# A change to a kernel

A Trainium2 kernel in raw Bass for eight cores. Each change is traced through the code before it is run; then its result is given, and at the end why.

## The inputs

From the reference program:

~~~python
kernel_name = 'mk_decoder_preln_d1_seqx_r8_0b6122'
~~~

The reference program's inputs, by name, type and shape, before any split over the cores:

~~~text
x: float32 [4, 256, 128]
ctx_1024: float32 [4, 1601, 128]
L0_attn_P_q: float32 [16, 128, 64]
L0_attn_P_k: float32 [16, 128, 64]
L0_attn_P_v: float32 [16, 128, 64]
L0_attn_P_o: float32 [16, 128, 64]
L0_xattn_Wq: float32 [128, 1024]
L0_xattn_bq: float32 [1024]
L0_xattn_Wk: float32 [128, 1024]
L0_xattn_bk: float32 [1024]
L0_xattn_Wv: float32 [128, 1024]
L0_xattn_bv: float32 [1024]
L0_xattn_Wo: float32 [1024, 128]
L0_xattn_bo: float32 [128]
L0_xattn_ln_gamma: float32 [128]
L0_xattn_ln_beta: float32 [128]
L0_ffn_w_gate: int32 [384, 128]
L0_ffn_w_up: int32 [384, 128]
L0_ffn_w_down: int32 [128, 384]
~~~

## The kernel

This version passes the check below. Parts that the changes do not touch are left out, as marked.

~~~python
from contextlib import ExitStack
import concourse.bass as bass
from concourse import mybir
ALU = mybir.AluOpType
ACT = mybir.ActivationFunctionType
AX = mybir.AxisListType
F32 = mybir.dt.float32
F32R = mybir.dt.float32r
BF16 = mybir.dt.bfloat16
I32 = mybir.dt.int32
EPS = 1e-5
MASKED = -1e30
CORES = 8
P = 128
def decoder_layer(nc, x, mask, ctx_t, ctx_k, pq, pk, pv, po, wq, bq_t, wk_t, bk_t, wv_t, bv_t, wo, bo, gamma, beta,
                  w_gate_t, w_up_t, w_down_t, out):
    SQ, D = x.shape
    SK = ctx_t.shape[1]
    HV = pv.shape[1]
    DK = 64
    H = HV // DK
    NP = H // 2
    KT = -(-SK // P)
    KL = SK - (KT - 1) * P
    FT = KT - 1
    SKP = SK + SK % 2
    BANK = 512
    CUTS = (0, BANK, 2 * BANK, 2 * BANK + (SK - 2 * BANK) // 4 * 2, SK)
    CH = len(CUTS) - 1
    HID = w_gate_t.shape[1]
    HT = HID // P
    TEMP = 1.0 / float(DK) ** 0.5
    SHARP = float(DK) ** 0.5
    GROUPS = H // 4
    with ExitStack() as ctx:
        def sb(name, shape, dt=F32):
            return ctx.enter_context(nc.sbuf_tensor(name, shape, dt))
        def pb(name, shape):
            return ctx.enter_context(nc.psum_tensor(name, shape, F32))
        def sem(name):
            return ctx.enter_context(nc.semaphore(name))
        w_pq, w_pk, w_pv = sb("w_pq", [P, HV]), sb("w_pk", [P, HV]), sb("w_pv", [P, HV])
        w_po = sb("w_po", [P, NP, D])
        w_wq = sb("w_wq", [P, HV])
        w_wk = sb("w_wk", [P, NP, D])
        w_wv = sb("w_wv", [P, NP, D])
        w_wo = sb("w_wo", [P, NP, D])
# ... lines 48 to 51 left out
        mask_in = sb("mask_in", [P, SQ])
        ctx_raw = sb("ctx_raw", [P, SKP])
        keys_raw = sb("keys_raw", [P, KT, D])
        ident = sb("ident", [P, P])
        ident_b = sb("ident_b", [P, P], BF16)
# ... lines 57 to 63 stand in the diff
        bo_all = sb("bo_all", [P, D])
        w_vo = sb("w_vo", [P, H, D])
        gate_w, up_w = sb("gate_w", [P, HID]), sb("up_w", [P, HID])
        down_w = sb("down_w", [P, HT, D])
        ctx_hi, ctx_lo = sb("ctx_hi", [P, SKP], F32R), sb("ctx_lo", [P, SKP], F32R)
        keys_hi, keys_lo = sb("keys_hi", [P, KT, D], F32R), sb("keys_lo", [P, KT, D], F32R)
        x_in = sb("x_in", [P, 2, D])
        x1, x2 = sb("x1", [P, D]), sb("x2", [P, D])
        xn0, xn1, xn2 = sb("xn0", [P, 2, D]), sb("xn1", [P, D]), sb("xn2", [P, D])
# ... lines 73 to 82 stand in the diff
        mx, mx3, nb, ebias = sb("mx", [P, H, CH]), sb("mx3", [P, H]), sb("nb", [P, H]), sb("ebias", [P, H])
        spare = sb("spare", [P, 1])
        sums, sum1, rsum = sb("sums", [P, H, CH]), sb("sum1", [P, H]), sb("rsum", [P, H])
        probs = sb("probs", [P, 2, SK])
        pt_hi, pt_lo = sb("pt_hi", [P, 2, KT, 2, P], F32R), sb("pt_lo", [P, 2, KT, 2, P], F32R)
# ... lines 88 to 91 left out
            return room[:, start:start + NP * n].rearrange("p (c n) -> p c n", n=n)
        qs_hi, qs_lo = pairs_at(0, P), pairs_at(NP * P, P)
        ks_hi, ks_lo = pairs_at(2 * NP * P, SQ), pairs_at(2 * NP * P + NP * SQ, SQ)
# ... lines 95 to 103 stand in the diff
        ps_z, ps_y = ps_zy[:, 0, :], ps_zy[:, 1, :]
        x_got, mask_got = sem("x_got"), sem("mask_got")
        pq_got, pk_got, pv_got, po_got = sem("pq_got"), sem("pk_got"), sem("pv_got"), sem("po_got")
        wq_got, wk_got, wv_got, wo_got = sem("wq_got"), sem("wk_got"), sem("wv_got"), sem("wo_got")
        ctx_got, keys_got = sem("ctx_got"), sem("keys_got")
# ... lines 109 to 115 stand in the diff
        dve_step, pool_step = sem("dve_step"), sem("pool_step")
        var_done, rstd_done = sem("var_done"), sem("rstd_done")
        xn0_done, xt0_mm, warm_done, xt0_dve = sem("xn0_done"), sem("xt0_mm"), sem("warm_done"), sem("xt0_dve")
# ... lines 119 to 132 stand in the diff
        g1_done = sem("g1_done")
        t_mm, t_done = sem("t_mm"), sem("t_done")
        qf_mm, qfhi_done, qflo_done = sem("qf_mm"), sem("qfhi_done"), sem("qflo_done")
        s_mm, ebias_done, exp_done = sem("s_mm"), sem("ebias_done"), sem("exp_done")
        pt_mm, pthi_done, ptlo_done = sem("pt_mm"), sem("pthi_done"), sem("ptlo_done")
        av_mm, z_cp, zlast_cp, y_mm, y_added = (sem(n) for n in ("av_mm", "z_cp", "zlast_cp", "y_mm", "y_added"))
        gate_mm, up_mm, gate_done, hact_done, down_mm = (sem(n) for n in ("gate_mm", "up_mm", "gate_done", "hact_done",
                                                                           "down_mm"))
        fin_done, out_put = sem("fin_done"), sem("out_put")
        block = ctx.enter_context(nc.Block())
        QF_PARTS = [(0, 0, 1), (1, 0, 1), (0, 1, 3), (1, 1, 3), (0, 4, 4), (1, 4, 4)]
        def qf_bank(part):
            return ps_t[part][:, :] if part < 2 else ps_zy[:, part % 2, :]
        def qf_part(part):
            a, p0, n = QF_PARTS[part]
            src = qf_bank(part)[:, 0:n * P].rearrange("p (c n) -> p c n", n=P)
            heads = slice(2 * p0 + a, 2 * (p0 + n - 1) + a + 1, 2)
            return src, qf_hi[:, heads, :], qf_lo[:, heads, :]
        def qf_parts_for(h):
            return max(i + 1 for i, (a, p0, n) in enumerate(QF_PARTS) if a == h % 2 and p0 <= h // 2 < p0 + n)
# ... lines 153 to 172 stand in the diff
        def group_tiles(g):
            return range(4 * g, min(4 * g + 4, KT))
        def tile_keys(i):
            return P if i < FT else KL
        def turned_group(u, g):
            j, a, n = u // 2, u % 2, tile_keys(4 * g)
            tiles = slice(group_tiles(g).start, group_tiles(g).stop)
            src = ps_t[g % 2][0:n, 0:len(group_tiles(g)) * P].rearrange("p (i q) -> p i q", q=P)
            return src, pt_hi[0:n, j % 2, tiles, a, :], pt_lo[0:n, j % 2, tiles, a, :]
        def chunks_for(g):
            return min(c + 1 for c in range(CH) if CUTS[c + 1] >= min((4 * g + 4) * P, SK))
        @block.sync
        def _(sp):
            def load(s, dst, src):
                sp.dma_start(dst, src).then_inc(s, 16)
# ... lines 188 to 200 stand in the diff
            load(rows_got, gamma_all[:, :], gamma.partition_broadcast(P))
            load(rows_got, beta_all[:, :], beta.partition_broadcast(P))
            load(ffn_got, gate_int[:, :], w_gate_t)
            load(ffn_got, up_int[:, :], w_up_t)
            load(ffn_got, down_int[:, :, :], w_down_t.rearrange("(c p) d -> p c d", p=P))
# ... lines 206 to 209 left out
        def _(pool):
            steps = [0]
            def then(ins):
                steps[0] += 1
                ins.then_inc(pool_step, 1)
                pool.wait_ge(pool_step, steps[0])
# ... lines 216 to 219 left out
            then(pool.memset(nhalf[:, :], -0.5))
            then(pool.memset(ident[:, :], 0.0))
            pool.affine_select(out=ident[:, :], in_=ident[:, :], compare_op=ALU.not_equal, fill=1.0, base=0,
                               pattern=[[-1, P]], channel_multiplier=1).then_inc(ident_done, 1)
# ... lines 224 to 245 stand in the diff
                then(pool.tensor_copy(bq_heads[rows, a:a + 1], bq_c[rows, 0:1]))
# ... lines 247 to 270 stand in the diff
                                    ALU.mult))
            half = NP // 2
            while half:
                ins = pool.tensor_tensor(bv_wo[:, 0:half, :], bv_wo[:, 0:half, :], bv_wo[:, half:2 * half, :], ALU.add)
                half //= 2
                if half:
# ... lines 277 to 287 stand in the diff
                pool.tensor_scalar(scaled, whole, 1.0 / 127.0, None, ALU.mult).then_inc(ffn_scaled, 1)
                pool.wait_ge(ffn_scaled, k + 1)
            inverse_root(2)
            inverse_root(3)
        @block.tensor
        def _(pe):
            def fold_values(first, last):
                for p in range(first, last):
                    for a in range(2):
                        rows = slice(a * DK, (a + 1) * DK)
                        mm = pe.matmul(vo_bank(p // 4, a)[:, p % 4 * P:(p % 4 + 1) * P], w_wv[rows, p, :],
                                       w_wo[rows, p, :], start=True, stop=True)
                    mm.then_inc(fold_mm, 1)
            def value_bias(room):
                pe.wait_ge(bv_done, 1)
                pe.matmul(room, ones[:, :], bv_wo[:, 0, :], start=True, stop=True).then_inc(bo_mm, 1)
            def keep_warm(n, bank):
# ... lines 305 to 320 stand in the diff
            def self_q(n):
                for p in range(4 * n, 4 * n + 4):
                    mm = pe.matmul(ps_t[n][:, (p % 4) * P:(p % 4 + 1) * P], w_pq[:, p * P:(p + 1) * P], xt0[:, 0:P],
                                   start=True, stop=True)
                mm.then_inc(qs_mm, 1)
            def self_k(n):
                for p in range(2 * n, 2 * n + 2):
                    dst, cols = ps_s[:, n, (p % 2) * SQ:(p % 2 + 1) * SQ], slice(p * P, (p + 1) * P)
                    pe.matmul(dst, pk_hi[:, cols], xs_hi, start=True, stop=False)
                    pe.matmul(dst, pk_hi[:, cols], xs_lo, start=False, stop=False)
                    mm = pe.matmul(dst, pk_lo[:, cols], xs_hi, start=False, stop=True)
                mm.then_inc(ks_mm, 1)
            def logits(g):
                banks = logit_bank(g)
                for a in range(2):
                    mask_logits(banks[:, a])
                for j in range(2):
                    p = 2 * g + j
                    for q, k, last in ((qs_hi, ks_hi, False), (qs_hi, ks_lo, False), (qs_lo, ks_hi, j == 1)):
                        for a in range(2):
                            rows = slice(a * DK, (a + 1) * DK)
# ... lines 342 to 356 stand in the diff
            pe.wait_ge(xt0_dve, 1)
            self_q(0)
            self_q(1)
            pe.wait_ge(pkhi_done, 1)
            pe.wait_ge(xslo_done, 2)
            pe.wait_ge(pklo_done, 1)
            self_k(0)
# ... lines 364 to 417 stand in the diff
            for a in range(2):
# ... lines 419 to 431 stand in the diff
                                   start=True, stop=True)
                mm.then_inc(qc_mm, 1)
            def fold_queries(part):
                a, p0, n = QF_PARTS[part]
                rows = slice(a * DK, (a + 1) * DK)
                for j in range(n):
                    mm = pe.matmul(qf_bank(part)[:, j * P:(j + 1) * P], w_wk[rows, p0 + j, :], q_c[rows, p0 + j, :],
                                   start=True, stop=True)
                mm.then_inc(qf_mm, 1)
            def bk_share(first, last, bank):
                for p in range(first, last):
                    mm = pe.matmul(bank[:, 2 * (p - first):2 * (p - first) + 2], q_c[:, p, :], bk_heads[:, p, :],
                                   start=True, stop=True)
                mm.then_inc(t_mm, 1)
# ... lines 446 to 474 left out
            def weigh(j, first, last):
                if first == 0 < last:
                    pe.wait_ge(ptlo_done, TG * (2 * j + 2) - 1)
                    if j == 0:
                        pe.wait_ge(qflo_done, 5)
                        pe.wait_ge(t_done, 2)
                        pe.wait_ge(keys_split, 2)
                    else:
                        pe.wait_ge(z_cp, j)
                if first < last == AV_STEPS:
                    pe.wait_ge(ptlo_done, TG * (2 * j + 2))
                for s in range(first, last):
                    mm = context_sum(j, s, ps_z[:, 0:2 * P], s == 0, s == AV_STEPS - 1)
                    if s == AV_STEPS - 1:
# ... lines 489 to 495 stand in the diff
                                   start=True, stop=True)
                mm.then_inc(y_mm, 1)
            AV_STEPS = 3 * KT
# ... lines 499 to 505 stand in the diff
            cross_q(0, 4, ps_s[:, CH - 1, :])
            pe.wait_ge(ctx_split, 2)
            for c in FIRST_ORDER:
                if c == CH - 1:
# ... lines 510 to 512 left out
            bk_share(0, 4, ps_t[0][:, :])
            pe.wait_ge(vo_cp, 4)
# ... lines 515 to 518 left out
            for u in range(H):
# ... lines 520 to 523 left out
                if u + 1 < H:
# ... lines 525 to 537 left out
                        pe.wait_ge(qflo_done, 4)
                        fold_queries(4)
                    if u == 1:
# ... lines 541 to 554 stand in the diff
                        value_bias(ps_y[:, 0:P])
                    if u % 2 == 0 and u >= 4:
                        project(u // 2 - 2)
# ... lines 558 to 587 left out
            pe.transpose(ps_t[0][:, 0:P], xn2[:, :], ident[:, :]).then_inc(xt_mm, 1)
# ... lines 589 to 596 left out
            for c in range(HT):
                pe.wait_ge(hact_done, c + 1)
                mm = pe.matmul(ps_t[1][:, 0:P], h_act[:, c, :], down_w[:, c, :], start=(c == 0), stop=(c == HT - 1))
            mm.then_inc(down_mm, 1)
        @block.scalar
        def _(act):
            def copy_vo(first, last, a):
                bank = vo_bank(first // 4, a)
# ... lines 605 to 616 stand in the diff
                cols = slice(k * HV // 2, (k + 1) * HV // 2)
                act.activation(pk_hi[:, cols], w_pk[:, cols], ACT.Copy).then_inc(pkhi_done, 1)
            def round_q(n):
                act.wait_ge(qs_mm, n + 1)
                act.activation(qs_hi[:, 4 * n:4 * n + 4, :], ps_t[n][:, :].rearrange("p (c n) -> p c n", n=P),
                               ACT.Copy, scale=SHARP).then_inc(qshi_done, 1)
            def round_k(n):
# ... lines 624 to 676 stand in the diff
            def cross_bias(p, src):
                act.activation(q_c[:, p, :], src, ACT.Identity, bias=bq_c[:, p:p + 1]).then_inc(qc_act, 1)
            def round_queries(part):
                act.wait_ge(qf_mm, part + 1)
                src, hi, _lo = qf_part(part)
                if part < 2:
                    act.activation(hi, src, ACT.Identity, bias=kq_bias[:, part:part + 1]).then_inc(qfhi_done, 1)
                else:
                    act.activation(hi, src, ACT.Copy).then_inc(qfhi_done, 1)
            act.wait_ge(wqk_cp, 1)
            round_queries(0)
            round_queries(1)
            act.wait_ge(qc_mm, 1)
# ... lines 690 to 701 stand in the diff
                    act.wait_ge(ebias_done, u + 1)
                    if u >= 2:
                        act.wait_ge(pt_mm, TG * (u - 1))
                w = chunk_width(c)
                act.activation(probs[:, u % 2, CUTS[c]:CUTS[c + 1]], ps_s[:, c, 0:w], ACT.Exp,
                               bias=ebias[:, u:u + 1], scale=TEMP,
                               accum_out=sums[:, u, c:c + 1]).then_inc(exp_done, 1)
            def round_turned(u, g):
# ... lines 710 to 713 left out
                src, hi, _lo = turned_group(u, g)
                act.activation(hi, src, ACT.Copy).then_inc(pthi_done, 1)
            def copy_z(j):
# ... lines 717 to 719 left out
                act.activation(z_sb[:, j % 2, :, :], ps_z[:, 0:2 * P].rearrange("p (a n) -> p a n", a=2),
                               ACT.Copy).then_inc(z_cp, 1)
            exps(0, 0)
            round_queries(3)
            for u in range(H):
# ... lines 725 to 733 left out
                if u == 0:
                    round_queries(4)
# ... lines 736 to 745 stand in the diff
            copy_z(NP - 2)
            act.wait_ge(spare_done, 2)
            act.activation(spare[:, :], spare[:, :], ACT.Silu).then_inc(spare_done, 1)
            for c in range(HT):
                act.wait_ge(gate_mm, c + 1)
                act.activation(h_gate[:, c, :], ps_s[:, c, 0:P], ACT.Silu).then_inc(gate_done, 1)
        @block.vector
        def _(dve):
            steps = [0]
            def mark(ins):
                steps[0] += 1
                ins.then_inc(dve_step, 1)
                return steps[0]
            def then(ins):
                dve.wait_ge(dve_step, mark(ins))
            def moments(tiles):
                told = [mark(dve.bn_stats(stats[:, t, :], src)) for t, src in enumerate(tiles)]
                for t in range(len(tiles)):
                    dve.wait_ge(dve_step, told[t])
# ... lines 765 to 781 left out
            dve.tensor_tensor(xs_lo[:, P:SQ], ps_s[:, 2, 0:P], xs_hi[:, P:SQ].bitcast(F32),
                              ALU.subtract).then_inc(xslo_done, 1)
            dve.wait_ge(xt0_dve, 1)
            dve.wait_ge(xshi_done, 2)
            dve.tensor_tensor(xs_lo[:, 0:P], xt0[:, :], xs_hi[:, 0:P].bitcast(F32), ALU.subtract).then_inc(xslo_done, 1)
            dve.wait_ge(pkhi_done, 1)
            dve.tensor_tensor(pk_lo[:, 0:HV // 2], w_pk[:, 0:HV // 2], pk_hi[:, 0:HV // 2].bitcast(F32),
                              ALU.subtract).then_inc(pklo_done, 1)
            def rest_q(n):
                dve.wait_ge(qshi_done, n + 1)
                dve.scalar_tensor_tensor(out=qs_lo[:, 4 * n:4 * n + 4, :],
                                         in0=ps_t[n][:, :].rearrange("p (c n) -> p c n", n=P), scalar=SHARP,
                                         in1=qs_hi[:, 4 * n:4 * n + 4, :].bitcast(F32), op0=ALU.mult,
                                         op1=ALU.subtract).then_inc(qslo_done, 1)
            def rest_k(n):
                dve.wait_ge(kshi_done, n + 1)
                dve.tensor_tensor(ks_lo[:, 2 * n:2 * n + 2, :], ps_s[:, n, :].rearrange("p (c n) -> p c n", n=SQ),
                                  ks_hi[:, 2 * n:2 * n + 2, :].bitcast(F32), ALU.subtract).then_inc(kslo_done, 1)
            def maxima_self(g, a):
# ... lines 801 to 806 stand in the diff
            rest_k(1)
            maxima_self(0, 0)
# ... lines 809 to 860 stand in the diff
            normalise(1, [x1[:, :]], [xn1[:, :]], xn_done)
            def start_sums():
                dve.wait_ge(bo_mm, 1)
                dve.wait_ge(rows_got, 48)
                dve.tensor_tensor(bo_all[:, :], ps_y[:, 0:P], bo_row[:, :], ALU.add).then_inc(bo_done, 1)
                dve.wait_ge(xn_done, 1)
                dve.tensor_tensor(xb[:, :], x1[:, :], beta_all[:, :], ALU.add)
                dve.wait_ge(bo_done, 1)
                dve.tensor_tensor(y[:, :], bo_all[:, :], xn1[:, :], ALU.add).then_inc(y_added, 1)
            dve.wait_ge(xt_mm, 1)
            dve.tensor_copy(xt1[:, :], ps_t[0][:, 0:P]).then_inc(xt_cp, 1)
            def query_rest(part):
                src, hi, lo = qf_part(part)
                dve.wait_ge(qfhi_done, part + 1)
                if part < 2:
                    dve.scalar_tensor_tensor(out=lo, in0=src, scalar=kq_bias[:, part:part + 1], in1=hi.bitcast(F32),
                                             op0=ALU.add, op1=ALU.subtract).then_inc(qflo_done, 1)
                else:
                    dve.tensor_tensor(lo, src, hi.bitcast(F32), ALU.subtract).then_inc(qflo_done, 1)
            def copy_share(k, first, last, bank):
# ... lines 881 to 884 left out
                dve.tensor_scalar(t_bk8[:, heads], share, TEMP, None, ALU.mult).then_inc(t_done, 1)
            def maximum(u, c):
                dve.wait_ge(s_mm, CH * u + (FIRST_ORDER.index(c) if u == 0 else c) + 1)
# ... lines 888 to 890 left out
            def exp_bias(u):
                third = mark(maximum(u, CH - 2 if u > 0 else FIRST_ORDER[CH - 2]))
                maximum(u, CH - 1)
                dve.wait_ge(dve_step, third)
                if u == 8:
                    dve.wait_ge(t_done, 2)
                three = mark(first_maxima(u))
                if u == 0:
# ... lines 899 to 908 stand in the diff
                if g == 0 and a == 0 and j >= 2:
                    dve.wait_ge(av_mm, j - 1)
                src, hi, lo = turned_group(u, g)
                dve.tensor_tensor(lo, src, hi.bitcast(F32), ALU.subtract).then_inc(ptlo_done, 1)
            def sum_weights(j):
                dve.wait_ge(exp_done, CH * (2 * j + 2))
                heads = slice(2 * j, 2 * j + 2)
                return dve.tensor_reduce(sum1[:, heads], sums[:, heads, :], AX.X, ALU.add)
            def inverse_weights(j):
                heads = slice(2 * j, 2 * j + 2)
# ... lines 919 to 1005 left out
    rows = x.shape[1] // 2
# ... lines 1007 to 1010 left out
    heads = a["L0_attn_P_q"].shape[0]
# ... lines 1012 to 1033 left out
    for core in range(CORES):
# ... lines 1035 to 1055 left out
~~~

## The check

Each version is built for the chip and then run in the instruction-level simulator with its race detector on. The run must end, and the outputs must be finite and agree with the reference within bounds. A version can fail by a data race, a semaphore race, a deadlock, NaN or inf, wrong values, a read of memory that it has not written, or a refusal by the build. The simulator fills memory that was never written with NaN and refuses most reads of bytes that still belong to an earlier tile.

## Change 1, to the kernel above

~~~diff
--- before.py
+++ after.py
@@ -57,7 +57,6 @@
         mask_b = sb("mask_b", [P, 2, SQ], BF16)
         warm = sb("warm", [P, P], BF16)
         nhalf = sb("nhalf", [P, 2])
-        head_ones = sb("head_ones", [P, 2])
         bk_heads, bq_heads = sb("bk_heads", [P, NP, 2]), sb("bq_heads", [P, 2])
         wq_turned, w_qk, kq_bias = sb("wq_turned", [P, P]), sb("w_qk", [P, 2, P]), sb("kq_bias", [P, 2])
         bv_wo, ones = sb("bv_wo", [P, NP, D]), sb("ones", [P, P])
@@ -73,10 +72,9 @@
         xt0, xt1, xt2 = sb("xt0", [P, P]), sb("xt1", [P, P]), sb("xt2", [P, P])
         stats, mv, var, rstd = sb("stats", [P, 2, 6]), sb("mv", [P, 2, 2]), sb("var", [P, 2]), sb("rstd", [P, 2])
         y, fin = sb("y", [P, D]), sb("fin", [P, D])
-        qs_own, ks_own = sb("qs_own", [P, NP, P]), sb("ks_own", [P, NP, P])
         nmx, sums_s, rsum_s = sb("nmx", [P, H]), sb("sums_s", [P, H]), sb("rsum_s", [P, H])
         xb = sb("xb", [P, D])
-        gap, e_diag, w_diag = sb("gap", [P, H]), sb("e_diag", [P, H]), sb("w_diag", [P, H])
+        e_diag, e_pick = sb("e_diag", [P, H]), sb("e_pick", [P, 2, P])
         q_c = sb("q_c", [P, NP, P])
         qf_hi, qf_lo = sb("qf_hi", [P, H, P], F32R), sb("qf_lo", [P, H, P], F32R)
         t_bk, t_bk8 = sb("t_bk", [P, H]), sb("t_bk8", [P, H])
@@ -95,9 +93,9 @@
         room_lo = pt_lo[:, :, :, :, :].rearrange("p r i a n -> p (r i a n)")
         pk_hi, pk_lo = (room_lo[:, k * HV:(k + 1) * HV] for k in range(2))
         xs_hi, xs_lo = (room_lo[:, 2 * HV + k * SQ:2 * HV + (k + 1) * SQ] for k in range(2))
-        qk_prod = probs[:, 1, 0:HV].rearrange("p (c n) -> p c n", c=NP)
         o_self = probs[:, 0, 0:HV]
         o_self_t = probs[:, 1, 0:HV].rearrange("p (c n) -> p c n", c=NP)
+        e_self = [probs[:, i // 2, HV + i % 2 * SQ:HV + (i % 2 + 1) * SQ] for i in range(4)]
         ps_s = pb("ps_s", [P, 4, 512])
         ps_t = [pb("ps_t0", [P, 512]), pb("ps_t1", [P, 512])]
         ps_zy = pb("ps_zy", [P, 2, 512])
@@ -109,7 +107,7 @@
         bias_got, rows_got, ffn_got = sem("bias_got"), sem("rows_got"), sem("ffn_got")
         ident_done, identb_done = sem("ident_done"), sem("identb_done")
         mask_done = sem("mask_done")
-        ones_done, pad_done, bk_done, bv_done = sem("ones_done"), sem("pad_done"), sem("bk_done"), sem("bv_done")
+        pad_done, bk_done, bv_done = sem("pad_done"), sem("bk_done"), sem("bv_done")
         ctxhi_done, ctx_split, keyshi_done, keys_split = (sem(n) for n in ("ctxhi_done", "ctx_split", "keyshi_done",
                                                                             "keys_split"))
         ffn_scaled, spare_done = sem("ffn_scaled"), sem("spare_done")
@@ -119,14 +117,11 @@
         xn_done, xt_mm, xt_cp = sem("xn_done"), sem("xt_mm"), sem("xt_cp")
         qs_mm, ks_mm, qshi_done, qslo_done, kshi_done, kslo_done = (sem(n) for n in ("qs_mm", "ks_mm", "qshi_done",
                                                                                      "qslo_done", "kshi_done", "kslo_done"))
-        qsown_done, ksown_done = sem("qsown_done"), sem("ksown_done")
         pkhi_done, pklo_done, pklo_pool = sem("pkhi_done"), sem("pklo_done"), sem("pklo_pool")
         xshi_done, xslo_done = sem("xshi_done"), sem("xslo_done")
-        prod_done, logit_mm, nmax_done, es_done = sem("prod_done"), sem("logit_mm"), sem("nmax_done"), sem("es_done")
-        diag_mm, gap_done, ediag_done = sem("diag_mm"), sem("gap_done"), sem("ediag_done")
-        vs_mm, os_done, ot_mm, ot_cp, ot_cp_dve, ys_mm, x1_done = (sem(n) for n in ("vs_mm", "os_done", "ot_mm", "ot_cp",
-                                                                                     "ot_cp_dve", "ys_mm", "x1_done"))
-        fold_last = sem("fold_last")
+        logit_mm, nmax_done, es_done, picked = sem("logit_mm"), sem("nmax_done"), sem("es_done"), sem("picked")
+        vs_mm, os_done, ot_mm, ot_cp, ys_mm, x1_done = (sem(n) for n in ("vs_mm", "os_done", "ot_mm", "ot_cp", "ys_mm",
+                                                                         "x1_done"))
         wqt_mm, wqt_cp, wqk_mm, wqk_cp = sem("wqt_mm"), sem("wqt_cp"), sem("wqk_mm"), sem("wqk_cp")
         fold_mm, vo_cp, bo_mm, bo_done = sem("fold_mm"), sem("vo_cp"), sem("bo_mm"), sem("bo_done")
         qc_mm, qc_act, qc_dve = sem("qc_mm"), sem("qc_act"), sem("qc_dve")
@@ -153,20 +148,21 @@
         def logit_bank(g):
             banks = (ps_zy[:, :, :], ps_s[:, 0:2, :], ps_s[:, 2:4, :], ps_zy[:, :, :])[g]
             return banks.rearrange("p a (j n) -> p a j n", j=2)
-        def turned_bank(g):
-            return (ps_s[:, 2, :], ps_s[:, 3, :], ps_t[0][:, :], ps_zy[:, 0, :])[g]
+        def turned(first, n=1):
+            bank = (ps_s[:, 0, :], ps_s[:, 1, :], ps_s[:, 3, :], ps_t[first % 2][:, :])[first // 2]
+            col = first % 2 * P
+            return bank[:, col:col + n * P]
         def up_bank(c):
             return (ps_s[:, 3, :], ps_z, ps_y)[c]
         def vo_bank(n, a):
-            return (ps_s[:, 1 + a, :], ps_zy[:, a, :])[n]
+            return (ps_s[:, a, :], ps_zy[:, a, :])[n]
         def y_last(a):
             return (ps_z, ps_s[:, 2, :])[a][:, 0:P]
         def chunk_width(c):
             return CUTS[c + 1] - CUTS[c]
-        WARM, LEAD_WARM, TURN_WARM = 44, 6, 24
-        DIAG = ps_s[:, 0, 0:H], ps_s[:, 1, 0:H]
-        Y_SELF = ps_s[:, 0, 0:P]
-        WQ_TURN = ps_s[:, 1, 0:P]
+        WARM, LEAD_WARM, LOGIT_WARM, VALUE_WARM, TURN_WARM = 36, 8, 16, 12, 24
+        Y_SELF = ps_s[:, 2, 0:P]
+        WQ_TURN = ps_t[1][:, 0:P]
         FIRST_ORDER = (2, 0, 1, 3)
         TAIL_WARM = 22
         TG = -(-KT // 4)
@@ -188,13 +184,16 @@
             load(x_got, x_in[:, :, :], x.rearrange("(t p) d -> p t d", p=P))
             load(pk_got, w_pk[:, :], pk)
             load(mask_got, mask_in[:, :], mask)
+            load(pv_got, w_pv[:, :], pv)
             load(bias_got, bq_c[:, :], bq_t)
             load(bias_got, bk_c[:, :], bk_t)
             load(bias_got, bv_c[:, :], bv_t)
-            load(pv_got, w_pv[:, :], pv)
             load(ctx_got, ctx_raw[:, 0:SK], ctx_t)
+            load(wq_got, w_wq[:, :], wq)
+            load(po_got, w_po[:, :, :], po.rearrange("(c p) d -> p c d", p=P))
+            load(wv_got, w_wv[:, :, :], wv_t)
             load(wo_got, w_wo[:, :, :], wo.rearrange("(c p) d -> p c d", p=P))
-            load(wv_got, w_wv[:, :, :], wv_t)
+            load(wk_got, w_wk[:, :, :], wk_t)
             load(keys_got, keys_raw[:, 0:FT, :], ctx_k[0:FT * P].rearrange("(i p) d -> p i d", p=P))
             load(keys_got, keys_raw[0:KL, FT, :], ctx_k[FT * P:SK])
             load(rows_got, bo_row[:, :], bo.partition_broadcast(P))
@@ -224,22 +223,18 @@
             pool.wait_ge(ident_done, 1)
             pool.tensor_copy(ident_b[:, :], ident[:, :]).then_inc(identb_done, 1)
             pool.wait_ge(identb_done, 1)
+            then(pool.memset(bk_heads[:, :, :], 0.0))
+            then(pool.memset(bq_heads[:, :], 0.0))
+            pool.memset(ctx_raw[:, SK:SKP], 0.0).then_inc(pad_done, 1)
+            pool.wait_ge(pad_done, 1)
             inverse_root(0, 2)
-            pool.wait_ge(mask_got, 16)
-            pool.tensor_copy(mask_b[:, :, :], mask_in[:, :].unsqueeze(1).broadcast_to([P, 2, SQ])).then_inc(mask_done, 1)
-            pool.wait_ge(mask_done, 1)
             pool.wait_ge(pkhi_done, 2)
             pool.tensor_tensor(pk_lo[:, HV // 2:HV], w_pk[:, HV // 2:HV], pk_hi[:, HV // 2:HV].bitcast(F32),
                                ALU.subtract).then_inc(pklo_pool, 1)
             pool.wait_ge(pklo_pool, 1)
-            then(pool.memset(head_ones[:, :], 0.0))
-            then(pool.memset(head_ones[0:DK, 0:1], 1.0))
-            pool.memset(head_ones[DK:P, 1:2], 1.0).then_inc(ones_done, 1)
-            pool.wait_ge(ones_done, 1)
-            then(pool.memset(bk_heads[:, :, :], 0.0))
-            then(pool.memset(bq_heads[:, :], 0.0))
-            pool.memset(ctx_raw[:, SK:SKP], 0.0).then_inc(pad_done, 1)
-            pool.wait_ge(pad_done, 1)
+            pool.wait_ge(mask_got, 16)
+            pool.tensor_copy(mask_b[:, :, :], mask_in[:, :].unsqueeze(1).broadcast_to([P, 2, SQ])).then_inc(mask_done, 1)
+            pool.wait_ge(mask_done, 1)
             pool.wait_ge(bias_got, 48)
             for a in range(2):
                 rows = slice(a * DK, (a + 1) * DK)
@@ -247,24 +242,17 @@
             then(pool.tensor_copy(bk_heads[0:DK, :, 0], bk_c[0:DK, :]))
             pool.tensor_copy(bk_heads[DK:P, :, 1], bk_c[DK:P, :]).then_inc(bk_done, 1)
             pool.wait_ge(bk_done, 1)
-            for k in range(2):
-                half = slice(k * NP // 2, (k + 1) * NP // 2)
-                pool.wait_ge(kslo_done, 2 * k + 2)
-                pool.tensor_tensor(ks_own[:, half, :], ks_hi[:, half, 0:P].bitcast(F32),
-                                   ks_lo[:, half, 0:P].bitcast(F32), ALU.add).then_inc(ksown_done, 1)
-                pool.wait_ge(ksown_done, k + 1)
-            for k in range(2):
-                half = slice(k * NP // 2, (k + 1) * NP // 2)
-                pool.wait_ge(qsown_done, k + 1)
-                pool.tensor_tensor(qk_prod[:, half, :], qs_own[:, half, :], ks_own[:, half, :],
-                                   ALU.mult).then_inc(prod_done, 1)
-                pool.wait_ge(prod_done, k + 1)
             pool.wait_ge(ctxhi_done, 1)
             for k, cols in enumerate((slice(0, 2 * BANK), slice(2 * BANK, SKP))):
                 pool.tensor_tensor(ctx_lo[:, cols], ctx_raw[:, cols], ctx_hi[:, cols].bitcast(F32),
                                    ALU.subtract).then_inc(ctx_split, 1)
                 pool.wait_ge(ctx_split, k + 1)
             inverse_root(1)
+            for k, (rows, tiles) in enumerate(((P, slice(0, FT)), (KL, slice(FT, KT)))):
+                pool.wait_ge(keyshi_done, k + 1)
+                pool.tensor_tensor(keys_lo[0:rows, tiles, :], keys_raw[0:rows, tiles, :],
+                                   keys_hi[0:rows, tiles, :].bitcast(F32), ALU.subtract).then_inc(keys_split, 1)
+                pool.wait_ge(keys_split, k + 1)
             then(pool.memset(ones[:, :], 1.0))
             pool.wait_ge(wo_got, 16)
             then(pool.tensor_tensor(bv_wo[:, :, :], w_wo[:, :, :], bv_c[:, :].unsqueeze(2).broadcast_to([P, NP, D]),
@@ -277,11 +265,6 @@
                     then(ins)
             ins.then_inc(bv_done, 1)
             pool.wait_ge(bv_done, 1)
-            for k, (rows, tiles) in enumerate(((P, slice(0, FT)), (KL, slice(FT, KT)))):
-                pool.wait_ge(keyshi_done, k + 1)
-                pool.tensor_tensor(keys_lo[0:rows, tiles, :], keys_raw[0:rows, tiles, :],
-                                   keys_hi[0:rows, tiles, :].bitcast(F32), ALU.subtract).then_inc(keys_split, 1)
-                pool.wait_ge(keys_split, k + 1)
             pool.wait_ge(ffn_got, 48)
             for k, (scaled, whole) in enumerate(((gate_w[:, :], gate_int[:, :]), (up_w[:, :], up_int[:, :]),
                                                  (down_w[:, :, :], down_int[:, :, :]))):
@@ -305,16 +288,16 @@
                 for _k in range(n):
                     pe.matmul(bank, ident_b[:, :], mask_b[:, :, :].rearrange("p j n -> p (j n)"), start=True,
                               stop=True)
-            def stay_warm(n):
+            def stay_warm(n, bank):
                 for _k in range(n):
-                    pe.matmul(ps_t[1][:, 0:P], warm[:, :], warm[:, :], start=True, stop=True)
+                    pe.matmul(bank[:, 0:P], warm[:, :], warm[:, :], start=True, stop=True)
             pe.wait_ge(warm_done, 1)
-            stay_warm(WARM)
+            stay_warm(WARM, ps_t[1])
             pe.wait_ge(ident_done, 1)
             for t in range(2):
                 pe.wait_ge(xn0_done, t + 1)
                 pe.transpose(ps_s[:, 3 - t, 0:P], xn0[:, t, :], ident[:, :]).then_inc(xt0_mm, 1)
-            stay_warm(LEAD_WARM)
+            stay_warm(LEAD_WARM, ps_t[1])
             def mask_logits(bank):
                 pe.matmul(bank.rearrange("p j n -> p (j n)"), ident_b[:, :],
                           mask_b[:, :, :].rearrange("p j n -> p (j n)"), start=True, stop=False)
@@ -342,15 +325,9 @@
                             mm = pe.matmul(banks[:, a, j, :], q[rows, p, :], k[rows, p, :], start=False, stop=last)
                             if last:
                                 mm.then_inc(logit_mm, 1)
-            def diagonal(k):
-                pe.wait_ge(ones_done, 1)
-                pe.wait_ge(prod_done, k + 1)
-                for p in range(k * NP // 2, (k + 1) * NP // 2):
-                    mm = pe.matmul(DIAG[k][:, 2 * p:2 * p + 2], qk_prod[:, p, :], head_ones[:, :], start=True, stop=True)
-                mm.then_inc(diag_mm, 1)
             def values(n):
+                pe.wait_ge(pv_got, 16)
                 pe.wait_ge(qslo_done, n + 1)
-                pe.wait_ge(qsown_done, n + 1)
                 pe.matmul(ps_t[n][:, :], xt0[:, :], w_pv[:, n * BANK:(n + 1) * BANK], start=True,
                           stop=True).then_inc(vs_mm, 1)
             pe.wait_ge(pq_got, 16)
@@ -364,54 +341,50 @@
             self_k(1)
             pe.wait_ge(pklo_pool, 1)
             self_k(2)
+            self_k(3)
             pe.wait_ge(mask_done, 1)
             pe.wait_ge(qslo_done, 1)
             pe.wait_ge(kslo_done, 1)
             logits(0)
-            self_k(3)
             pe.wait_ge(kslo_done, 2)
             logits(1)
             pe.wait_ge(qslo_done, 2)
             pe.wait_ge(kslo_done, 4)
             logits(2)
-            pe.wait_ge(pv_got, 16)
             values(0)
-            values(1)
+            stay_warm(LOGIT_WARM, ps_t[1])
             pe.wait_ge(es_done, 4)
             logits(3)
-            pe.wait_ge(es_done, 8)
             pe.wait_ge(wq_got, 16)
             pe.transpose(WQ_TURN, w_wq[:, 0:P], ident[:, :]).then_inc(wqt_mm, 1)
-            diagonal(0)
+            pe.wait_ge(es_done, 8)
+            stay_warm(VALUE_WARM, ps_s[:, 1, :])
             pe.wait_ge(wqt_cp, 1)
-            diagonal(1)
+            values(1)
+            def turn_self(c):
+                return pe.transpose(turned(c), o_self[:, c * P:(c + 1) * P],
+                                    ident[:, :])
+            def project_self(c):
+                return pe.matmul(Y_SELF, o_self_t[:, c, :], w_po[:, c, :], start=(c == 0), stop=(c == NP - 1))
+            for g in range(2):
+                pe.wait_ge(os_done, g + 1)
+                turn_self(2 * g)
+                turn_self(2 * g + 1).then_inc(ot_mm, 1)
+            pe.wait_ge(wv_got, 16)
+            pe.wait_ge(wo_got, 16)
+            pe.wait_ge(ot_cp, 2)
+            fold_values(0, 4)
             pe.wait_ge(po_got, 16)
-            def turn_self(g):
-                pe.wait_ge(os_done, g + 1)
-                for c in range(2 * g, 2 * g + 2):
-                    mm = pe.transpose(turned_bank(g)[:, (c % 2) * P:(c % 2 + 1) * P],
-                                      o_self[:, c * P:(c + 1) * P], ident[:, :])
-                mm.then_inc(ot_mm, 1)
-            def project_self(g):
-                if g < GROUPS - 1:
-                    pe.wait_ge(ot_cp, g + 1)
-                else:
-                    pe.wait_ge(ot_cp_dve, 1)
-                for c in range(2 * g, 2 * g + 2):
-                    mm = pe.matmul(Y_SELF, o_self_t[:, c, :], w_po[:, c, :], start=(c == 0), stop=(c == NP - 1))
-                return mm
             pe.wait_ge(es_done, 12)
-            turn_self(0)
-            turn_self(1)
-            pe.wait_ge(gap_done, 1)
-            project_self(0)
-            project_self(1)
-            turn_self(2)
-            project_self(2)
+            for c in range(4):
+                project_self(c)
+            pe.wait_ge(os_done, 3)
+            turn_self(4)
+            turn_self(5).then_inc(ot_mm, 1)
+            pe.wait_ge(ot_cp, 3)
+            project_self(4)
+            project_self(5)
             pe.wait_ge(es_done, H)
-            turn_self(3)
-            mm = project_self(3)
-            mm.then_inc(ys_mm, 1)
             pe.wait_ge(wqt_cp, 1)
             pe.wait_ge(wk_got, 16)
             pe.wait_ge(bk_done, 1)
@@ -419,13 +392,16 @@
                 rows = slice(a * DK, (a + 1) * DK)
                 pe.matmul(ps_zy[:, a, 0:P], wq_turned[rows, :], w_wk[rows, 0, :], start=True, stop=True)
             pe.matmul(ps_y[:, P:P + 2], w_wk[:, 0, :], bq_heads[:, :], start=True, stop=True).then_inc(wqk_mm, 1)
-            pe.wait_ge(wo_got, 16)
-            pe.wait_ge(wv_got, 16)
-            pe.wait_ge(gap_done, 2)
-            fold_values(0, 4)
+            for c in range(NP - 2, NP):
+                pe.wait_ge(os_done, c - 2)
+                turn_self(c).then_inc(ot_mm, 1)
+            for c in range(NP - 2, NP):
+                pe.wait_ge(ot_cp, c - 2)
+                mm = project_self(c)
+            mm.then_inc(ys_mm, 1)
             pe.wait_ge(wqk_cp, 1)
-            fold_values(4, 5)
-            stay_warm(TURN_WARM)
+            fold_values(4, NP)
+            stay_warm(TURN_WARM, ps_t[1])
             def cross_q(first, last, bank):
                 for p in range(first, last):
                     mm = pe.matmul(bank[:, (p - first) * P:(p - first + 1) * P], w_wq[:, p * P:(p + 1) * P], xt1[:, :],
@@ -489,7 +465,7 @@
                         mm.then_inc(av_mm, 1)
             def project(j):
                 pe.wait_ge(z_cp, j + 1)
-                pe.wait_ge(vo_cp, 5)
+                pe.wait_ge(vo_cp, 4)
                 pe.wait_ge(y_added, j + 1)
                 for a in range(2):
                     mm = pe.matmul(ps_y[:, a * P:(a + 1) * P], z_sb[:, j % 2, a, :], w_vo[:, 2 * j + a, :],
@@ -499,7 +475,6 @@
             AV_CUTS = (0, 3, 6, 18, 18, 21, 25, AV_STEPS, AV_STEPS)
             pe.wait_ge(xn_done, 1)
             pe.transpose(ps_t[0][:, 0:P], xn1[:, :], ident[:, :]).then_inc(xt_mm, 1)
-            fold_values(5, NP - 1)
             pe.wait_ge(xt_cp, 1)
             for a in range(2):
                 pe.matmul(qf_bank(a)[:, 0:P], w_qk[:, a, :], xt1[:, :], start=True, stop=True).then_inc(qf_mm, 1)
@@ -541,14 +516,8 @@
                         pe.wait_ge(qflo_done, 5)
                         bk_share(4, NP, ps_z)
                     turn(u, 2)
-                    if u == 0:
-                        for a in range(2):
-                            rows = slice(a * DK, (a + 1) * DK)
-                            pe.matmul(ps_y[:, a * P:(a + 1) * P], w_wv[rows, NP - 1, :], w_wo[rows, NP - 1, :],
-                                      start=True, stop=True).then_inc(fold_last, 1)
-                            pe.wait_ge(fold_last, a + 1)
                     if u == 1:
-                        pe.wait_ge(vo_cp, 5)
+                        pe.wait_ge(vo_cp, 4)
                         fold_queries(5)
                     if u == 3:
                         pe.wait_ge(qflo_done, len(QF_PARTS))
@@ -605,12 +574,7 @@
                 act.activation(w_vo[:, slice(2 * first + a, 2 * last + a - 1, 2), :],
                                bank[:, 0:(last - first) * P].rearrange("p (c n) -> p c n", n=P),
                                ACT.Copy).then_inc(vo_cp, 1)
-            def load(s, dst, src):
-                act.dma_start(dst, src).then_inc(s, 16)
-            load(pq_got, w_pq[:, :], pq)
-            load(po_got, w_po[:, :, :], po.rearrange("(c p) d -> p c d", p=P))
-            load(wq_got, w_wq[:, :], wq)
-            load(wk_got, w_wk[:, :, :], wk_t)
+            act.dma_start(w_pq[:, :], pq).then_inc(pq_got, 16)
             act.wait_ge(spare_done, 1)
             act.activation(spare[:, :], spare[:, :], ACT.Exp).then_inc(spare_done, 1)
             def round_keys_weight(k):
@@ -624,53 +588,33 @@
                 act.wait_ge(ks_mm, n + 1)
                 act.activation(ks_hi[:, 2 * n:2 * n + 2, :], ps_s[:, n, :].rearrange("p (c n) -> p c n", n=SQ),
                                ACT.Copy).then_inc(kshi_done, 1)
-            def keep_q(n):
-                act.wait_ge(qslo_done, n + 1)
-                act.activation(qs_own[:, 4 * n:4 * n + 4, :], ps_t[n][:, :].rearrange("p (c n) -> p c n", n=P),
-                               ACT.Copy, scale=SHARP).then_inc(qsown_done, 1)
             def exp_self(g, i):
                 act.wait_ge(nmax_done, 2 * g + i // 2 + 1)
-                logit = logit_bank(g)[:, i // 2, i % 2, :]
-                act.activation(logit, logit, ACT.Exp, bias=nmx[:, 4 * g + i:4 * g + i + 1],
+                if g > 0:
+                    act.wait_ge(picked, 4 * (g - 1) + i + 1)
+                act.activation(e_self[i], logit_bank(g)[:, i // 2, i % 2, :], ACT.Exp, bias=nmx[:, 4 * g + i:4 * g + i + 1],
                                accum_out=sums_s[:, 4 * g + i:4 * g + i + 1]).then_inc(es_done, 1)
-            def exp_diagonal(k):
-                heads = slice(k * H // 2, (k + 1) * H // 2)
-                act.wait_ge(gap_done, k + 1)
-                act.activation(e_diag[:, heads], gap[:, heads], ACT.Exp).then_inc(ediag_done, 1)
             act.wait_ge(xt0_mm, 2)
             act.activation(xs_hi[:, P:SQ], ps_s[:, 2, 0:P], ACT.Copy).then_inc(xshi_done, 1)
             act.wait_ge(xt0_dve, 1)
             act.activation(xs_hi[:, 0:P], xt0[:, :], ACT.Copy).then_inc(xshi_done, 1)
             act.wait_ge(pk_got, 16)
             round_keys_weight(0)
+            round_keys_weight(1)
             round_q(0)
-            round_keys_weight(1)
             round_k(0)
             round_q(1)
-            round_k(1)
-            round_k(2)
-            keep_q(0)
-            for i in range(4):
-                exp_self(0, i)
-            round_k(3)
-            keep_q(1)
-            for i in range(4):
-                exp_self(1, i)
-            for i in range(4):
-                exp_self(2, i)
-            exp_diagonal(0)
-            for i in range(3):
-                exp_self(3, i)
-            exp_diagonal(1)
-            exp_self(3, 3)
-            for g in range(GROUPS - 1):
-                act.wait_ge(ot_mm, g + 1)
-                act.activation(o_self_t[:, 2 * g:2 * g + 2, :],
-                               turned_bank(g)[:, 0:2 * P].rearrange("p (c n) -> p c n", n=P),
-                               ACT.Copy).then_inc(ot_cp, 1)
+            for n in range(1, 4):
+                round_k(n)
+            for g in range(GROUPS):
+                for i in range(4):
+                    exp_self(g, i)
             act.wait_ge(wqk_mm, 1)
             act.activation(w_qk[:, :, :], ps_zy[:, :, 0:P], ACT.Copy)
             act.activation(kq_bias[:, :], ps_y[:, P:P + 2], ACT.Copy).then_inc(wqk_cp, 1)
+            act.wait_ge(keys_got, 32)
+            for rows, tiles in ((P, slice(0, FT)), (KL, slice(FT, KT))):
+                act.activation(keys_hi[0:rows, tiles, :], keys_raw[0:rows, tiles, :], ACT.Copy).then_inc(keyshi_done, 1)
             act.wait_ge(fold_mm, 4)
             copy_vo(0, 4, 0)
             copy_vo(0, 4, 1)
@@ -690,12 +634,9 @@
             act.wait_ge(bias_got, 48)
             for p in range(4):
                 cross_bias(p, ps_s[:, CH - 1, p * P:(p + 1) * P])
-            act.wait_ge(fold_mm, NP - 1)
-            copy_vo(4, NP - 1, 0)
-            copy_vo(4, NP - 1, 1)
-            act.wait_ge(keys_got, 32)
-            for rows, tiles in ((P, slice(0, FT)), (KL, slice(FT, KT))):
-                act.activation(keys_hi[0:rows, tiles, :], keys_raw[0:rows, tiles, :], ACT.Copy).then_inc(keyshi_done, 1)
+            act.wait_ge(fold_mm, NP)
+            copy_vo(4, NP, 0)
+            copy_vo(4, NP, 1)
             round_queries(2)
             def exps(u, c):
                 if c == 0:
@@ -736,10 +677,6 @@
                 round_turned(u, 2)
                 if u + 1 < H:
                     exps(u + 1, 0)
-                if u == 0:
-                    act.wait_ge(fold_last, 2)
-                    act.activation(w_vo[:, H - 2:H, :], ps_y[:, 0:2 * P].rearrange("p (a n) -> p a n", a=2),
-                                   ACT.Copy).then_inc(vo_cp, 1)
                 if u == 1:
                     round_queries(5)
             round_turned(H - 1, 3)
@@ -801,6 +738,31 @@
                 dve.wait_ge(logit_mm, 2 * g + a + 1)
                 cols = slice(4 * g + 2 * a, 4 * g + 2 * a + 2)
                 dve.tensor_reduce(nmx[:, cols], logit_bank(g)[:, a], AX.X, ALU.max, negate=True).then_inc(nmax_done, 1)
+            def pick_own(h):
+                dve.wait_ge(es_done, h + 1)
+                if h >= 2:
+                    dve.wait_ge(picked, h - 1)
+                dve.scalar_tensor_tensor(out=e_pick[:, h % 2, :], in0=e_self[h % 4][:, 0:P], scalar=1.0,
+                                         in1=ident[:, :], op0=ALU.mult, op1=ALU.mult,
+                                         accum_out=e_diag[:, h:h + 1]).then_inc(picked, 1)
+            def weigh_value(h):
+                dve.wait_ge(picked, h + 1)
+                return dve.tensor_scalar(o_self[:, h * DK:(h + 1) * DK], ps_t[h // 8][:, h % 8 * DK:(h % 8 + 1) * DK],
+                                         e_diag[:, h:h + 1], rsum_s[:, h:h + 1], ALU.mult, ALU.mult)
+            def weigh_values(heads):
+                for h in heads:
+                    pick_own(h)
+                cols = slice(heads[0], heads[-1] + 1)
+                inverted = mark(dve.reciprocal(rsum_s[:, cols], sums_s[:, cols]))
+                dve.wait_ge(dve_step, inverted)
+                dve.wait_ge(vs_mm, heads[0] // 8 + 1)
+                for h in heads:
+                    ins = weigh_value(h)
+                ins.then_inc(os_done, 1)
+            def copy_turned(n, first, last):
+                dve.wait_ge(ot_mm, n)
+                dve.tensor_copy(o_self_t[:, first:last, :],
+                                turned(first, last - first).rearrange("p (c n) -> p c n", n=P)).then_inc(ot_cp, 1)
             rest_q(0)
             rest_k(0)
             rest_q(1)
@@ -809,52 +771,26 @@
             maxima_self(0, 1)
             rest_k(2)
             rest_k(3)
-            for g in range(1, GROUPS):
+            for g in range(1, GROUPS - 1):
                 maxima_self(g, 0)
                 maxima_self(g, 1)
-            def invert_sums(heads):
-                dve.wait_ge(es_done, heads.stop)
-                return mark(dve.reciprocal(rsum_s[:, heads], sums_s[:, heads]))
-            def weights(heads, inverted):
-                dve.wait_ge(ediag_done, heads.start // 8 + 1)
-                dve.wait_ge(dve_step, inverted)
-                return mark(dve.tensor_tensor(w_diag[:, heads], e_diag[:, heads], rsum_s[:, heads], ALU.mult))
-            def diagonal_gap(k):
-                heads = slice(k * H // 2, (k + 1) * H // 2)
-                dve.wait_ge(diag_mm, k + 1)
-                dve.wait_ge(nmax_done, GROUPS * (k + 1))
-                dve.tensor_tensor(gap[:, heads].rearrange("p (g a j) -> p g a j", a=2, j=2),
-                                  DIAG[k][:, heads].rearrange("p (g j a) -> p g a j", a=2, j=2),
-                                  nmx[:, heads].rearrange("p (g a j) -> p g a j", a=2, j=2),
-                                  ALU.add).then_inc(gap_done, 1)
-            def weigh_values(g, weighed):
-                dve.wait_ge(vs_mm, g // 2 + 1)
-                dve.wait_ge(dve_step, weighed)
-                dve.tensor_tensor(o_self[:, g * 256:(g + 1) * 256].rearrange("p (h k) -> p h k", k=DK),
-                                  ps_t[g // 2][:, g % 2 * 256:(g % 2 + 1) * 256].rearrange("p (h k) -> p h k", k=DK),
-                                  w_diag[:, 4 * g:4 * g + 4].unsqueeze(2).broadcast_to([P, 4, DK]),
-                                  ALU.mult).then_inc(os_done, 1)
+            weigh_values(range(4))
             dve.wait_ge(ctx_got, 16)
             dve.wait_ge(pad_done, 1)
             dve.tensor_copy(ctx_hi[:, :], ctx_raw[:, :]).then_inc(ctxhi_done, 1)
+            maxima_self(GROUPS - 1, 0)
+            maxima_self(GROUPS - 1, 1)
             dve.wait_ge(wqt_mm, 1)
             dve.tensor_copy(wq_turned[:, :], WQ_TURN).then_inc(wqt_cp, 1)
-            diagonal_gap(0)
-            inverted = invert_sums(slice(0, 8))
-            weighed = weights(slice(0, 8), inverted)
-            weigh_values(0, weighed)
-            weigh_values(1, weighed)
-            diagonal_gap(1)
-            inverted = invert_sums(slice(8, 12))
-            weighed = weights(slice(8, 12), inverted)
-            weigh_values(2, weighed)
-            inverted = invert_sums(slice(12, H))
-            weighed = weights(slice(12, H), inverted)
-            weigh_values(3, weighed)
-            g = GROUPS - 1
-            dve.wait_ge(ot_mm, GROUPS)
-            dve.tensor_copy(o_self_t[:, 2 * g:2 * g + 2, :],
-                            turned_bank(g)[:, 0:2 * P].rearrange("p (c n) -> p c n", n=P)).then_inc(ot_cp_dve, 1)
+            weigh_values(range(4, 8))
+            copy_turned(1, 0, 2)
+            copy_turned(2, 2, 4)
+            weigh_values(range(8, 12))
+            copy_turned(3, 4, 6)
+            weigh_values(range(12, 14))
+            weigh_values(range(14, H))
+            copy_turned(4, NP - 2, NP - 1)
+            copy_turned(5, NP - 1, NP)
             dve.wait_ge(ys_mm, 1)
             dve.tensor_tensor(x1[:, :], Y_SELF, x_in[:, 0, :], ALU.add).then_inc(x1_done, 1)
             dve.wait_ge(x1_done, 1)
@@ -899,10 +835,10 @@
                     copy_share(0, 0, 4, ps_t[0][:, :])
                     dve.wait_ge(t_done, 1)
                 dve.wait_ge(dve_step, three)
-                then(dve.scalar_tensor_tensor(out=nb[:, u:u + 1], in0=mx[:, u, CH - 1:CH], scalar=mx3[:, u:u + 1],
-                                              in1=t_bk[:, u:u + 1], op0=ALU.max, op1=ALU.add))
-                dve.scalar_tensor_tensor(out=ebias[:, u:u + 1], in0=nb[:, u:u + 1], scalar=-TEMP,
-                                         in1=t_bk8[:, u:u + 1], op0=ALU.mult, op1=ALU.add).then_inc(ebias_done, 1)
+                then(dve.tensor_scalar(nb[:, u:u + 1], mx[:, u, CH - 1:CH], mx3[:, u:u + 1], t_bk[:, u:u + 1], ALU.max,
+                                       ALU.add))
+                dve.tensor_scalar(ebias[:, u:u + 1], nb[:, u:u + 1], -TEMP, t_bk8[:, u:u + 1], ALU.mult,
+                                  ALU.add).then_inc(ebias_done, 1)
             def rest_turned(u, g):
                 j, a = u // 2, u % 2
                 dve.wait_ge(pthi_done, TG * u + g + 1)
~~~

### Trace

1. Hunks in order.
- Buffers: `head_ones`, `qs_own`, `ks_own`, `gap`, `w_diag` go. `e_pick` [P,2,P] (1 KiB) comes. `e_self` is four 256-column views of `probs`.
- Semaphores: `ones_done`, `qsown_done`, `ksown_done`, `prod_done`, `diag_mm`, `gap_done`, `ediag_done`, `ot_cp_dve`, `fold_last` go. `picked` comes.
- Banks: `turned(c)` uses ps_s 0, 1, 3 and ps_t. `vo_bank(0,a)` moves to ps_s 0/1, `Y_SELF` to ps_s 2, `WQ_TURN` to ps_t[1].
- Loads: only `w_pq` stays on the scalar queue.
- Pool: memsets first, mask copy later, product blocks removed, key split before the bias sum.
- PE: self_k(3) earlier, new warm runs, values(1) after `wqt_cp`, turns and projections per column, folds at 0..4 and 4..8, `vo_cp` target 5 to 4.
- ACT: exps go to SBUF, later copies are reordered.
- DVE: `pick_own`, `weigh_value(s)`, `copy_turned`, and two `tensor_scalar` forms in `exp_bias`.

2. Sizes. `GROUPS = H // 4` and `exp_self` over 4·GROUPS heads fit H=16, NP=8, HV=1024, SQ=256. `round_turned(H - 1, 3)` gives TG=4, so SK>1536. `e_self` covers columns 1024..1536 in each row of `probs`, inside SK. `o_self` and `o_self_t` stop at 1024, so there is no overlap. SBUF shrinks by about 7 KiB per partition.

3. Does self_k(3) overwrite live bank 3 data? Bank 3 held the first transpose. `pe.wait_ge(xt0_dve, 1)` and `xslo_done` 2 come first, which also frees bank 2. The pk halves: self_k(2) and self_k(3) wait for `pklo_pool` 1, and pool incremented it after `pkhi_done` 2.

4. Logit banks. logits(0) goes to ps_zy. logits(1) goes to ps_s 0:2 after `kslo_done` 2, and rest_k(0), rest_k(1) were the last readers. logits(2) goes to ps_s 2:4 after `kslo_done` 4. logits(3) goes to ps_zy after `es_done` 4, and each exp waits for its maximum, so DVE has finished too.

5. ps_t. values(0) writes ps_t[0] after `qslo_done` 1; rest_q(0) itself waited for the ACT reader, and keep_q, the other reader, is removed. LOGIT_WARM writes ps_t[1] after `qslo_done` 2. The transpose into WQ_TURN follows on PE. values(1) comes after `wqt_cp` 1, so the DVE copy of ps_t[1] is finished. VALUE_WARM writes ps_s 1 after `es_done` 8, when group 1 has been read.

6. New handshake. `exp_self(g,i)` waits `picked >= 4(g-1)+i+1`. For g=1,i=0 that is 1, the pick of head 0, the last reader of e_self[0]. For g=2,i=1 it is 6, head 5. For g=3,i=3 it is 12, head 11. In `pick_own(h)`, `es_done` h+1 covers the read; e_pick[h%2] is reused after `picked` h-1, meaning head h-2 is finished. Head 15 waits for 14. `picked` has only DVE increments, in order.

7. Is `ident` ready when DVE reads it? DVE has no direct `ident_done` wait at this place. es_done follows logits, which follow the PE transposes behind `pe.wait_ge(ident_done, 1)`. The chain orders it.

8. Does the pick give the right number? Column 4g+2a+j was the order of old `gap` ("g a j"), `nmx` and `sums_s`, and the old weights met values column for column. New `e_self[h % 4]` holds the exp of the same column. The product with ident, summed, leaves the row's own entry exp(logit+nmx). Formerly the logit came without the mask; the new one includes mask_b on the diagonal. That is equal if the own position is unmasked, as in a causal mask. The lines preparing the mask are left out. `accum_out` of the two-multiply form must sum; the Trainium skill does not say which reduction that instruction uses. Both SBUF inputs start at partition 0, so the quadrant hazard does not arise.

9. Weighing. `tensor_scalar` reads [P,64] of PSUM with two fp32 [P,1] scalars, equal dtypes. `picked` h+1 guards e_diag and `dve_step` guards rsum_s, so the stale-scalar hazard on consecutive Vector instructions is closed by semaphores. `vs_mm` is 1 for heads 0..7 and 2 from head 8. os_done takes 1..5 for heads 0-3, 4-7, 8-11, 12-13, 14-15. The Trainium skill describes VectorE's queue as strict FIFO, and the increment sits on the last write.

10. Turns. c=0,1 in bank 0 need os 1; c=2,3 in bank 1 need os 2; both banks are free by es 8. Fold 0..4 rewrites banks 0/1 after `ot_cp` 2. Its two row tiles use separate banks. c=4,5 in bank 3 and Y_SELF in bank 2 follow es 12. c=6 writes ps_t[0] after os 4, when heads 0-7 are long read. c=7 writes ps_t[1] after os 5, when heads 8-15 are read. TURN_WARM rewrites ps_t[1] only after `ot_cp` 5.

11. Does anything clear Y_SELF's bits mid-accumulation? A start flag clears the bank's bits over the written quadrants. Between project_self(0) and (7), PE writes bank 3, ps_zy, ps_t[0] and ps_t[1]. Bank 2 is untouched.

12. Cycle hunt. DVE runs maxima for groups 1 and 2, then picks 0-3 (es 4, vs_mm 1). PE reaches logits(2) and values(0) without es. DVE then waits logit_mm 7,8; logits(3) needs es 4 only. `wqt_mm` precedes PE's es 8 wait. Picks 4-7 need es 8, which needs picked 4. PE at `wqt_cp` is served before weigh 4-7. copy_turned(2) needs os 2, already given. Picks 8-11 need es 12, which needs picked 8. ot_mm 3 needs ot_cp 2, es 12, os 3. PE's es 16 needs picked 12, given before copy_turned(3). ot_mm 4,5 need os 4,5, both before copy_turned(4). ACT waits wqk_mm, issued before the last turns. No cycle.

13. Moved copies. copy_vo(0,4) now reads banks 0/1 while later scores write 2,0,1,3. The query parts those scores use come from `round_queries` on ACT, queued after those copies. The exact score waits are left out. Old bank 2, first in FIRST_ORDER, sat behind the same ACT sequence. fold_values(4,8) writes ps_zy after wqk_cp. copy_vo(4,8) waits for fold_mm 8 and brings vo_cp to 4, and PE waits for 4 after bk_share. fold_queries(5) rewrites ps_y after `qflo_done` 4, already waited for part 4.

14. Pool and loads. keyshi is incremented on ACT after wqk_cp, and ACT's path does not need pool's later bias sum. inverse_root(1) still precedes it, and DVE supplies the variance independently. All loaded tensors keep a load and their semaphore totals. The pad memset precedes `pad_done`.

15. exp_bias. max(mx,mx3)+t_bk and nb·(-TEMP)+t_bk8 are the same formulas; `then` guards nb and `three` guards mx3.

16. Weighing it up: no race, cycle or unwritten read was found. The riskiest new access is ACT's overwrite of `e_self[i]`, closed by `act.wait_ge(picked, 4 * (g - 1) + i + 1)`. What remains open is the accumulator's reduction and the mask's diagonal. The forecast is a pass.

Verdict before the run: it passes the check (chance of passing: 86 in 100).

### Result

The version passed the check. It also gave the right result on a Trainium2 chip.

## Why change 1 passed

A near version failed with a data race:

~~~text
PsumBankConflict: PSUM bank conflict (core 0): PE WRITE(ps_t0) and the earlier DVE READ(ps_t0) both use PSUM bank 4, partitions 0-31, and nothing orders them: the earlier instruction is DVE instruction #65 and engine PE is only synchronized with DVE instructions through #64.
Prior Instruction I-1996 : DVE TensorCopy out=[dt.float32@probs_set+2369:[[3202, 128], [1, 128]]] in=[dt.float32@ps_t0_set:[[512, 128], [1, 128]]]  update:S[ot_cp]++1
[cut]
~~~

From that version to this one (the hunks that bear on the fault; 2 others are left out):

~~~diff
--- before.py
+++ after.py
@@ -149,6 +149,8 @@
             banks = (ps_zy[:, :, :], ps_s[:, 0:2, :], ps_s[:, 2:4, :], ps_zy[:, :, :])[g]
             return banks.rearrange("p a (j n) -> p a j n", j=2)
-        def turned_bank(g):
-            return (ps_s[:, 0, :], ps_s[:, 1, :], ps_s[:, 3, :], ps_t[0][:, :])[g]
+        def turned(first, n=1):
+            bank = (ps_s[:, 0, :], ps_s[:, 1, :], ps_s[:, 3, :], ps_t[first % 2][:, :])[first // 2]
+            col = first % 2 * P
+            return bank[:, col:col + n * P]
         def up_bank(c):
             return (ps_s[:, 3, :], ps_z, ps_y)[c]
@@ -361,5 +363,5 @@
             values(1)
             def turn_self(c):
-                return pe.transpose(turned_bank(c // 2)[:, (c % 2) * P:(c % 2 + 1) * P], o_self[:, c * P:(c + 1) * P],
+                return pe.transpose(turned(c), o_self[:, c * P:(c + 1) * P],
                                     ident[:, :])
             def project_self(c):
@@ -757,7 +762,6 @@
             def copy_turned(n, first, last):
                 dve.wait_ge(ot_mm, n)
-                cols = slice(first % 2 * P, ((last - 1) % 2 + 1) * P)
                 dve.tensor_copy(o_self_t[:, first:last, :],
-                                turned_bank(first // 2)[:, cols].rearrange("p (c n) -> p c n", n=P)).then_inc(ot_cp, 1)
+                                turned(first, last - first).rearrange("p (c n) -> p c n", n=P)).then_inc(ot_cp, 1)
             rest_q(0)
             rest_k(0)
~~~

The tightest place is the last pair of turned columns. PE issues `turn_self(6)` after `os_done` 4 and `turn_self(7)` after `os_done` 5. PE has waited for `ot_cp` 3 by then, but neither turn waits for `ot_cp` 4, so DVE's `copy_turned(4, NP - 2, NP - 1)` may still be reading column 6 while PE writes column 7. The line that keeps this safe is `bank = (..., ps_t[first % 2][:, :])[first // 2]`: column 6 lies in ps_t0 and column 7 in ps_t1.

In the near version `turned_bank(3)` put both columns in `ps_t[0][:, :]`. Its message names a DVE TensorCopy that reads 128 columns of ps_t0. It writes at probs+2369, and with a row of 3202 = 2 × 1601 that is 1601 + 6 × 128, so it is the copy of column 6. The PE write is not printed; it is likely `turn_self(7)`, since PE was synchronized only through #64, likely the weighing that gives `os_done` 5.

The columns are disjoint. The rule, from the PSUM skill page and the message, is that two engines must be ordered by bank and quadrant, not by address. `turn_self` and `copy_turned` both use `turned`, so writer and reader moved together. Two hunks of the near diff are not printed; what they do is not shown here.

The trace in hindsight. The forecast was right. Step 10 decided it: column 6 goes to ps_t[0] after `os_done` 4, column 7 to ps_t[1] after `os_done` 5, and TURN_WARM comes only after `ot_cp` 5. It did not say outright that the copy of column 6 can overlap the turn of column 7. The last step named `picked` as the riskiest access, which is a real handshake but not the one the near version broke. Step 8 rested on left-out mask lines and on an assumed summing accumulator; the result settles both for the check's inputs. Step 13 rested partly on left-out score waits, and the clean run shows no conflict there.

To carry over. When a change splits a two-column PSUM hand-off into one semaphore count per column, check whether the second PE write can overlap the first column's read; if nothing orders them, the columns need different banks, and disjoint addresses are not enough.
